# A change to a kernel

A Trainium2 kernel in raw Bass. Each change is traced through the code before it is run; then its result is given, and at the end why.

## The inputs

The reference program's inputs, by name, type and shape:

~~~text
L0_attn_x: float32 [1, 2048, 128]
L0_attn_Wqkv: float32 [128, 384]
L0_attn_bqkv: float32 [384]
L0_attn_Wout: float32 [128, 128]
L0_attn_bout: float32 [128]
L0_ffn_fast_b: float32 [16, 16]
L0_ffn_w_fc: float32 [512, 128]
L0_ffn_w_proj: float32 [128, 512]
L0_ffn_u: float32 [512, 16]
L0_ffn_v: float32 [16, 128]
L0_ffn_gate: float32 []
L1_attn_Wq: float32 [128, 128]
L1_attn_Wk: float32 [128, 128]
L1_attn_Wv: float32 [128, 128]
L1_attn_Wo: float32 [128, 128]
L1_ffn_wq: float32 [128, 128]
L1_ffn_wk: float32 [128, 128]
L1_ffn_wv: float32 [128, 128]
L1_ffn_wo: float32 [128, 128]
L1_ffn_w_router: float32 [128, 8]
L1_ffn_wg: float32 [8, 128, 384]
L1_ffn_wu: float32 [8, 128, 384]
L1_ffn_wd: float32 [8, 384, 128]
L1_ffn_g1: float32 [128]
L1_ffn_g2: float32 [128]
~~~

## The kernel

This version passes the check below. Parts that the changes do not touch are left out, as marked.

~~~python
from contextlib import ExitStack
import numpy as np
import concourse.bass as bass
from concourse import mybir
P = 128
S = 2048
T = S // P
H, D = 16, 8
HQ = 4
NQ = H // HQ
CH = 512
NC = S // CH
TC = CH // P
E = 8
# ... lines 15 to 18 left out
STACK = 8 * D
KROWS = 96
Q_PARTS = (0, 1, 2, 0, 1, 2, 0, 1)
K_PARTS = (0, 0, 0, 1, 1, 1, 2, 2)
SM_SCALE = float(1.0 / np.sqrt(D))
F32 = mybir.dt.float32
BF16 = mybir.dt.bfloat16
# ... lines 26 to 52 stand in the diff
    def then(self, ins):
        self.n += 1
        ins.then_inc(self.sem, 1)
        self.eng.wait_ge(self.sem, self.n)
class Core:
    def __init__(self, nc, ctx):
        self.nc, self.ctx = nc, ctx
    def sb(self, name, shape, dt=F32):
        return self.ctx.enter_context(self.nc.sbuf_tensor(name, shape, dt))
    def sem(self, name):
        return self.ctx.enter_context(self.nc.semaphore(name))
    def dram(self, name, shape, dt):
        return self.nc.dram_tensor(name, shape, dt, kind="Internal").ap()
def fresh(eng, value, most):
    if value is None or isinstance(value, int):
# ... lines 68 to 71 left out
def wait_apart(eng, sem, value, ticks):
    eng.wait_ge(sem, value)
    eng.sem_inc(ticks, 1)
def load(nc, core, tag, pairs):
    landed = core.sem(f"{tag}_landed")
    with nc.Block() as block:
        @block.sync
        def _(sp):
            for dst, src in pairs[0::2]:
                sp.dma_start(dst, src).then_inc(landed, 16)
            sp.wait_ge(landed, 16 * len(pairs))
        @block.scalar
        def _(act):
            for dst, src in pairs[1::2]:
                act.dma_start(dst, src).then_inc(landed, 16)
def constants(nc, core, c):
    made = core.sem("const_made")
    with nc.Block() as block:
# ... lines 90 to 95 stand in the diff
            ch.then(pool.affine_select(out=c["ident"][:], in_=c["ident"][:], compare_op=ALU.not_equal, fill=1.0,
                                       base=0, pattern=[[-1, P]], channel_multiplier=1))
            ch.then(pool.affine_select(out=c["identb"][:], in_=c["identb"][:], compare_op=ALU.not_equal, fill=1.0,
                                       base=0, pattern=[[-1, P]], channel_multiplier=1))
            ch.then(pool.affine_select(out=c["future"][:], in_=c["future"][:], compare_op=ALU.is_ge, fill=MASKED,
                                       base=0, pattern=[[-1, P]], channel_multiplier=1))
def norm_transpose(nc, core, ps, ident, tag, src, tok, cols, rms_gain=None, eps=1e-5):
# ... lines 103 to 107 left out
    chain = core.sem(f"{tag}_chain")
    var_ready, root_ready = core.sem(f"{tag}_var"), core.sem(f"{tag}_root")
    tok_ready, transposed, moved = core.sem(f"{tag}_tok"), core.sem(f"{tag}_tr"), core.sem(f"{tag}_moved")
    with nc.Block() as block:
        @block.vector
        def _(dve):
            ch = Chain(dve, chain)
# ... lines 115 to 136 left out
        def _(act):
            act.wait_ge(var_ready, 1)
            act.activation(root[:], var[:], ACT.Sqrt).then_inc(root_ready, 1)
            for n in range(NC):
                act.wait_ge(transposed, n + 1)
                act.copy(cols[:, n * CH:(n + 1) * CH], ps[:, n, :]).then_inc(moved, 1)
        @block.tensor
        def _(pe):
            for t in range(T):
                pe.wait_ge(tok_ready, t + 1)
                ins = pe.transpose(ps[:, t // TC, (t % TC) * P:(t % TC + 1) * P], tok[:, t, :], ident[:])
                if t % TC == TC - 1:
                    ins.then_inc(transposed, 1)
# ... lines 150 to 155 left out
def project_values(pe, ps, cols, wv, ready, free, v):
    for n in range(NC):
        for i in range(TC):
            t = n * TC + i
            ins = pe.matmul(ps[:, 4 + n, i * P:(i + 1) * P], cols[:, t * P:(t + 1) * P], wv, start=True, stop=True)
        ins.then_inc(ready, 1)
def qkv_plain(nc, core, ps, tag, cols, wqkv, bias, bias_v, values, parts_dram):
# ... lines 163 to 166 left out
    mm, moved, chain = core.sem(f"{tag}_mm"), core.sem(f"{tag}_moved"), core.sem(f"{tag}_chain")
    vmm, kb, split, stored = core.sem(f"{tag}_vmm"), core.sem(f"{tag}_kb"), core.sem(f"{tag}_split"), core.sem(f"{tag}_stored")
    with nc.Block() as block:
        @block.tensor
        def _(pe):
            for x in range(2):
                for n in range(NC):
                    if x:
                        pe.wait_ge(moved, n + 1)
                    pe.matmul(ps[:, n, :], wqkv[:, x * P:(x + 1) * P], cols[:, n * CH:(n + 1) * CH],
                              start=True, stop=True).then_inc(mm, 1)
            project_values(pe, ps, cols, wqkv[:, 2 * P:3 * P], vmm, None, None)
        @block.scalar
        def _(act):
            act.wait_ge(kb, 1)
            for x in range(2):
                for n in range(NC):
                    act.wait_ge(mm, x * NC + n + 1)
                    act.activation(flat[:, x, n * CH:(n + 1) * CH], ps[:, n, :], ACT.Identity,
                                   bias=(biask[:] if x else bias[:, 0:1]),
                                   scale=(SM_SCALE if x else 1.0)).then_inc(moved, 1)
        @block.vector
        def _(dve):
            ch = Chain(dve, chain)
            dve.tensor_scalar(biask[:], bias[:, 1:2], SM_SCALE, None, ALU.mult).then_inc(kb, 1)
            for x in range(2):
                dve.wait_ge(moved, NC * (x + 1))
                split_parts(dve, ch, flat[:, x, :], parts[:, x], rest[:]).then_inc(split, 1)
            for n in range(NC):
                dve.wait_ge(vmm, n + 1)
                dve.tensor_tensor(values[:, n * TC:(n + 1) * TC, :],
                                  ps[:, 4 + n, :].rearrange("p (a b) -> p a b", a=TC),
                                  bias_v[:].rearrange("p (o b) -> p o b", o=1).to_broadcast([P, TC, P]), ALU.add)
        @block.sync
        def _(sp):
            for x in range(2):
                sp.wait_ge(split, x + 1)
                sp.dma_start(parts_dram[x].rearrange("a p t -> p a t"), parts[:, x]).then_inc(stored, 16)
            sp.wait_ge(stored, 32)
def qkv_rope(nc, core, ps, tag, cols, wq, wqr, wk, wkr, wv, cos, sin, values, finish, k_scale, parts_dram=None,
             out=None):
    flat = out if out is not None else core.sb(f"{tag}_qk", [P, 2, S])
    turn = core.sb(f"{tag}_turn", [P, S])
    mm, used, chain = core.sem(f"{tag}_mm"), core.sem(f"{tag}_used"), core.sem(f"{tag}_chain")
# ... lines 211 to 213 left out
    with nc.Block() as block:
        @block.tensor
        def _(pe):
            for x, (w, wr) in enumerate(((wq, wqr), (wk, wkr))):
                for n in range(NC):
                    u = x * NC + n
                    if u >= 2:
                        pe.wait_ge(used, 2 * (u - 1))
                    for y, ww in enumerate((w, wr)):
                        ins = pe.matmul(ps[:, 2 * (u % 2) + y, :], ww, cols[:, n * CH:(n + 1) * CH],
                                        start=True, stop=True)
                    ins.then_inc(mm, 1)
            project_values(pe, ps, cols, wv, vmm, None, None)
        @block.vector
        def _(dve):
            ch = Chain(dve, chain)
            for x in range(2):
                s = k_scale if x else 1.0
                for n in range(NC):
# ... lines 233 to 237 left out
                    dve.scalar_tensor_tensor(out=turn[:, sl], in0=ps[:, 2 * (u % 2) + 1, :], scalar=s,
                                             in1=sin[:, sl], op0=ALU.mult, op1=ALU.mult).then_inc(used, 1)
                dve.wait_ge(used, 2 * NC * (x + 1))
                ch.then(dve.tensor_tensor(flat[:, x, :], flat[:, x, :], turn[:], ALU.add))
                if finish == "relu":
                    ch.then(dve.tensor_scalar(flat[:, x, :], flat[:, x, :], 0.0, None, ALU.max))
                else:
                    split_parts(dve, ch, flat[:, x, :], parts[:, x], turn[:]).then_inc(split, 1)
                    dve.wait_ge(split, x + 1)
        @block.scalar
        def _(act):
            for n in range(NC):
                act.wait_ge(vmm, n + 1)
                act.copy(values[:, n * TC:(n + 1) * TC, :],
                         ps[:, 4 + n, :].rearrange("p (a b) -> p a b", a=TC)).then_inc(vmoved, 1)
        if parts_dram is not None:
            @block.sync
            def _(sp):
                for x in range(2):
                    sp.wait_ge(split, x + 1)
# ... lines 258 to 271 stand in the diff
    nothing = core.sb(f"{tag}_nothing", [P, 8])
    qs2 = qs[:].rearrange("p a h t -> p (a h t)")
    ks2 = ks[:].rearrange("p a h t -> p (a h t)")
    ctx2 = ctxu[:].rearrange("p a t -> p (a t)")
    QB = HQ * S
# ... lines 277 to 286 stand in the diff
            dve.memset(ctxu[:, 0, :], 1.0)
            dve.memset(vq[:], 0.0).then_inc(prepared, 1)
            dve.wait_ge(prepared, 1)
            dve.memset(vq[:, :, :, D:D + 1], 1.0)
    staged = core.sem(f"{tag}_staged")
    v_placed = core.sem(f"{tag}_v_placed")
    a_scored = core.sem(f"{tag}_a_scored")
    a_free = core.sem(f"{tag}_a_free")
    neg_ready = core.sem(f"{tag}_neg_ready")
    chain = core.sem(f"{tag}_chain")
    rows_ready = core.sem(f"{tag}_rows_ready")
    max_stored = core.sem(f"{tag}_max_stored")
    max_loaded = core.sem(f"{tag}_max_loaded")
# ... lines 300 to 302 left out
    pv_done = core.sem(f"{tag}_pv_done")
# ... lines 304 to 308 left out
    with nc.Block() as block:
        @block.sync
        def _(sp):
            def stage(j, buf):
                for x, (stack, which) in enumerate(((qs2, Q_PARTS), (ks2, K_PARTS))):
                    for r, part in enumerate(which):
                        sp.dma_start(
                            stack[r * D:(r + 1) * D, bass.ds(buf * QB, QB)].rearrange("d (h t) -> d h t", h=HQ),
                            parts_dram[x, part, bass.ds(j * HQ * D, HQ * D), :].rearrange("(h d) t -> d h t", h=HQ)
# ... lines 318 to 330 stand in the diff
                             ctx2[D:P:32, bass.ds(j * S, S)]).then_inc(den_out, 16)
                sp.wait_ge(den_out, j * 16 + 16)
                sp.dma_start(dens[:], den_dram[bass.ds(j, 1)].rearrange("o g (a b) -> (o g a) b", b=HQ * S // P)
                             ).then_inc(den_in, 16)
                sp.wait_ge(rden_made, j + 1)
                sp.dma_start(rden_dram[bass.ds(j, 1)].rearrange("o g (a b) -> (o g a) b", b=HQ * S // P),
                             rdens[:]).then_inc(rden_out, 16)
                sp.wait_ge(rden_out, j * 16 + 16)
                sp.wait_ge(scaled, j + 1)
# ... lines 340 to 379 stand in the diff
                ins.then_inc(a_scored, 1)
            def scores(j, buf, k, heads):
                cq, t = GROUPS[k]
                skip = max(0, t - TC * cq) * P
                for g in heads:
                    pe.wait_ge(exped, j * HQ * NG + HQ * k + g + 1)
                    pe.matmul(ps[:, B0 + g, skip:CH], ks2[0:KROWS, bass.ds(buf * QB + g * S + t * P, P)],
                              qs2[0:KROWS, bass.ds(buf * QB + g * S + cq * CH + skip, CH - skip)],
                              start=True, stop=True).then_inc(b_scored, 1)
            def product(j, k):
                cq, t = GROUPS[k]
                skip = max(0, t - TC * cq) * P
                pe.wait_ge(exped, j * HQ * NG + HQ * k + 2 * HQ)
                if k in DIAG:
                    pe.wait_ge(masked, j * len(DIAG) + DIAG.index(k) + 1)
                if t == 0:
                    pe.wait_ge(ctx_moved, j * NC + cq + 1)
                for g in range(HQ):
                    ins = pe.matmul(ps[32 * g:32 * g + 32, O0, skip:CH], vq[:, t, g, :],
                                    probs[:, k % RING, g, skip:CH], start=(t == 0), stop=(k == LAST[cq]),
                                    skip_group_check=True)
# ... lines 401 to 432 stand in the diff
                for k, (cq, t) in enumerate(GROUPS):
                    skip = max(0, t - TC * cq) * P
                    act.wait_ge(pv_done, j * NG + k + 1)
                    for g in range(HQ):
                        act.wait_ge(b_scored, j * HQ * NG + HQ * k + g + 1)
                        act.activation(probs[:, k % RING, g, skip:CH], ps[:, B0 + g, skip:CH],
                                       ACT.Exp).then_inc(exped, 1)
            with act.Fori(0, NQ) as j:
                body(j)
        @block.gpsimd
        def _(pool):
            def mask(j, n):
                k = DIAG[n]
                cq, t = GROUPS[k]
                skip = (t - TC * cq) * P
                tri = probs[:, k % RING, :, skip:skip + P]
                wait_apart(pool, exped, j * HQ * NG + HQ * k + 2 * HQ, ticks_pool)
                pool.affine_select(out=tri, in_=tri, compare_op=ALU.is_ge, fill=0.0, base=0,
                                   pattern=[[0, HQ], [1, P]], channel_multiplier=-1).then_inc(masked, 1)
            def scale(j):
                pool.wait_ge(rden_in, j * 64 + 64)
                ctx = ctx2[:, bass.ds(j * S, S)]
                pool.tensor_tensor(ctx, ctx, rrows[:], ALU.mult).then_inc(scaled, 1)
            pool.memset(nothing[:, 0:1], 0.0).then_inc(scaled, 1)
            with pool.Fori(0, NQ) as j:
                for n in range(len(DIAG)):
                    mask(j, n)
                    if n == 3 * TC - 1:
                        scale(j)
            scale(NQ)
        @block.vector
        def _(dve):
            def place_values(j):
# ... lines 466 to 494 stand in the diff
                dve.tensor_copy(ctx2[:, bass.ds(j * S + S + cq * CH, CH)], ps[:, O0, :]
                                ).then_inc(ctx_moved, 1)
# ... lines 497 to 524 stand in the diff
    with nc.Block() as block:
        @block.tensor
        def _(pe):
            for n in range(NC):
                for i in range(TC):
                    t = n * TC + i
                    for q in range(NQ):
                        ins = pe.matmul(ps[:, n, i * P:(i + 1) * P], ctxu[:, 1 + q, t * P:(t + 1) * P], wo[:, q, :],
                                        start=(q == 0), stop=(q == NQ - 1))
                ins.then_inc(done, 1)
        @block.vector
        def _(dve):
            for n in range(NC):
                dve.wait_ge(done, n + 1)
                sl = slice(n * TC, (n + 1) * TC)
                dve.tensor_tensor(out[:, sl, :], ps[:, n, :].rearrange("p (a b) -> p a b", a=TC), base[:, sl, :],
                                  ALU.add).then_inc(chain, 1)
def ffn0_weights(nc, core, ps, ident, w_fc, w_proj, fbT, v, uT, gate, fcT, projT):
    G = F0 // P
    sums = core.sb("f0_sums", [P, G + 1])
# ... lines 545 to 549 left out
    chain, made, small = core.sem("f0_chain"), core.sem("f0_made"), core.sem("f0_small")
    turned, m1_moved, lowrank = core.sem("f0_turned"), core.sem("f0_m1_moved"), core.sem("f0_lowrank")
    wide = [w_fc[:].rearrange("p a b -> p (a b)"), w_proj[:]]
    with nc.Block() as block:
# ... lines 554 to 583 left out
        def _(pe):
            pe.matmul(ps[0:RANK, 2, 0:P], fbT[:], v[:], start=True, stop=True).then_inc(small, 1)
            for x in range(2):
                for g in range(G):
                    pe.wait_ge(made, x * G + g + 1)
                    ins = pe.transpose(ps[:, x, g * P:(g + 1) * P], tern[:, x, g * P:(g + 1) * P], ident[:])
            ins.then_inc(turned, 1)
            pe.wait_ge(m1_moved, 1)
            pe.matmul(ps[:, 3, :], m1[:], uT[:], start=True, stop=True).then_inc(lowrank, 1)
def ffn0(nc, core, ps, cols, fcT, projT, acc):
    G = F0 // P
    relu = core.sb("ffn0_relu", [P, 2, G, CH])
    up, relued, squared, down, added = (core.sem(f"ffn0_{n}") for n in ("up", "relued", "squared", "down", "added"))
    with nc.Block() as block:
        @block.tensor
        def _(pe):
            for n in range(NC + 1):
# ... lines 601 to 606 left out
                if n:
# ... lines 608 to 611 left out
                    for i in range(TC):
                        for g in range(G):
                            ins = pe.matmul(ps[:, 4 + m % 2, i * P:(i + 1) * P], relu[:, m % 2, g, i * P:(i + 1) * P],
                                            projT[:, g, :], start=(g == 0), stop=(g == G - 1))
                    ins.then_inc(down, 1)
        @block.scalar
        def _(act):
            for n in range(NC):
                if n >= 2:
                    act.wait_ge(down, n - 1)
                for g in range(G):
                    act.wait_ge(up, n * G + g + 1)
                    act.activation(relu[:, n % 2, g, :], ps[:, g, :], ACT.Relu).then_inc(relued, 1)
# ... lines 625 to 636 left out
def linear_attention(nc, core, ps, ident, qk, values, wo, blocks, acc):
# ... lines 638 to 646 left out
    turned, moved, summed, chain, weights, applied, normed, projected, ones_made, added = (core.sem(f"la_{n}") for n in names)
    with nc.Block() as block:
        @block.tensor
        def _(pe):
            for t in range(T):
                ins = pe.transpose(ps[:, t // TC, (t % TC) * P:(t % TC + 1) * P], qk[:, 1, t * P:(t + 1) * P], ident[:])
                if t % TC == TC - 1:
                    ins.then_inc(turned, 1)
# ... lines 655 to 660 left out
            ins.then_inc(summed, 1)
            pe.wait_ge(weights, 1)
            for n in range(NC):
# ... lines 664 to 666 left out
                pe.matmul(ps[:, 7, :], vk[:], qk[:, 0, n * CH:(n + 1) * CH], start=True, stop=True).then_inc(applied, 1)
            for n in range(NC):
# ... lines 669 to 672 left out
                ins.then_inc(projected, 1)
        @block.scalar
        def _(act):
            for n in range(NC):
                act.wait_ge(turned, n + 1)
                act.copy(ktok[:, n * TC:(n + 1) * TC, :],
                         ps[:, n, :].rearrange("p (a b) -> p a b", a=TC)).then_inc(moved, 1)
# ... lines 680 to 698 left out
def route(nc, core, ps, cols, w_router, order, combine):
    shape = [P, T, E]
    logits, left, pick, first, second, ex = (core.sb(f"rt_{n}", shape) for n in
                                             ("logits", "left", "pick", "first", "second", "ex"))
# ... lines 703 to 706 left out
    scored, chain, shifted, exped = core.sem("rt_scored"), core.sem("rt_chain"), core.sem("rt_shifted"), core.sem("rt_exped")
    def wide(x):
        return x[:].rearrange("p (t o) -> p t o", o=1).to_broadcast(shape)
    with nc.Block() as block:
        @block.tensor
        def _(pe):
            for t in range(T):
                ins = pe.matmul(ps[:, 0, t * E:(t + 1) * E], cols[:, t * P:(t + 1) * P], w_router[:], start=True, stop=True)
            ins.then_inc(scored, 1)
# ... lines 716 to 738 left out
        def _(act):
            act.wait_ge(shifted, 1)
            act.activation(ex[:], ex[:], ACT.Exp).then_inc(exped, 1)
def experts(nc, core, ps, cols, wg, wu, wd, combine, acc):
# ... lines 743 to 752 left out
    with nc.Block() as block:
# ... lines 754 to 756 left out
        def _(pe):
# ... lines 758 to 772 left out
            def down_product(e, half, n):
# ... lines 774 to 777 left out
                for i in range(TC):
                    for h in range(HC):
                        ins = pe.matmul(ps[:, 4 + n % 2, i * P:(i + 1) * P], act_[:, n % 2, h, i * P:(i + 1) * P],
                                        wdn[:, h * P:(h + 1) * P], start=(h == 0), stop=(h == HC - 1))
                ins.then_inc(down, 1)
# ... lines 783 to 787 left out
        def _(sp):
            with sp.Fori(0, E // 2) as pair:
                e = pair * 2
                for half in range(2):
                    sp.wait_ge(down, e * NC + NC * (half + 1))
                    wgn, wun, wdn = weights(half)
                    one = bass.ds(e + half, 1)
                    sp.dma_start(wgn, wg[one].rearrange("o d h -> (o d) h")).then_inc(w_placed[half], 16)
                    sp.dma_start(wun, wu[one].rearrange("o d h -> (o d) h")).then_inc(w_placed[half], 16)
# ... lines 797 to 799 left out
        def _(act):
            with act.Fori(0, E // 2) as pair:
                e = pair * 2
                for u in range(2 * W_UNIT):
                    act.wait_ge(gu, e * W_UNIT + u + 1)
                    act.wait_ge(mixed, e * W_UNIT + u + 1)
                    act.activation(silu[:, u % 2, :], ps[:, 2 * (u % 2), :], ACT.Silu).then_inc(silued, 1)
        @block.vector
        def _(dve):
            def add(e, half, n):
                d = half * NC + n
                dve.wait_ge(down, e * NC + d + 1 + 2 * NC)
                for i in range(TC):
                    t = n * TC + i
                    ins = dve.scalar_tensor_tensor(out=acc[:, t, :], in0=ps[:, 4 + n % 2, i * P:(i + 1) * P],
                                                   scalar=combine2[:, bass.ds(e * T + half * T + t, 1)],
                                                   in1=acc[:, t, :], op0=ALU.mult, op1=ALU.add)
                ins.then_inc(added, 1)
# ... lines 818 to 823 left out
            with dve.Fori(0, E // 2) as pair:
# ... lines 825 to 833 left out
                                              ALU.mult).then_inc(mixed, 1)
                        if n:
                            add(e, half, n - 1)
                    add(e, half, NC - 1)
def build(nc, a, out):
    with ExitStack() as outer:
# ... lines 840 to 853 stand in the diff
        def quad_rows(wo, dst):
            return [(dst[32 * g:32 * g + D, :, :], wo.rearrange("(q g d) n -> g d q n", q=NQ, g=HQ)[g])
                    for g in range(HQ)]
        def zero(tag, tensors):
            z = core.sem(f"{tag}_zero")
            with nc.Block() as block:
                @block.vector
                def _(dve):
                    for t in tensors:
# ... lines 863 to 869 stand in the diff
            constants(nc, core, c)
            with ExitStack() as early:
                e0 = Core(nc, early)
                wqkv, bias, bias_v = e0.sb("wqkv", [P, 3 * P]), e0.sb("bias", [P, 2]), e0.sb("bias_v", [P, P])
                w_fc, w_proj = e0.sb("w_fc", [P, F0 // P, P]), e0.sb("w_proj", [P, F0])
                fbT, v, uT, gate = e0.sb("fbT", [RANK, RANK]), e0.sb("v", [RANK, P]), e0.sb("uT", [RANK, F0]), e0.sb("gate", [P, 1])
                fcT, projT = e0.sb("fcT", [P, F0]), e0.sb("projT", [P, F0 // P, P])
                load(nc, core, "l0", [
                    (x[:], tokens(a["x"])), (wqkv[:], a["Wqkv"]),
                    (bias[:], a["bqk"]), (bias_v[:], a["bv"].partition_broadcast(P)),
                    (bout[:], a["bout"].partition_broadcast(P)),
                    (w_fc[:], a["w_fc"].rearrange("(g p) d -> p g d", p=P)), (w_proj[:], a["w_proj"]),
# ... lines 882 to 888 stand in the diff
                    @block.vector
                    def _(dve):
# ... lines 891 to 903 stand in the diff
                e1 = Core(nc, early)
                wl = e1.sb("wl", [P, 6, P])
                wf = e1.sb("wf", [P, 5, P])
                g1 = e1.sb("g1", [P, P])
                cos, sin = e1.sb("cos", [P, S]), e1.sb("sin", [P, S])
                blocks = e1.sb("blocks", [P, P])
                load(nc, w1, "l1", [
                    *[(wl[:, i, :], a[n]) for i, n in enumerate(("Wq", "Wq_turned", "Wk", "Wk_turned", "Wv", "Wo"))],
                    *[(wf[:, i, :], a[n]) for i, n in enumerate(("wq", "wq_turned", "wk", "wk_turned", "wv"))],
                    (g1[:], a["g1"].partition_broadcast(P)), (blocks[:], a["blocks"]),
                    (cos[:], a["cos_pairs"]), (sin[:], a["sin_pairs"]), *quad_rows(a["wo"], wo)])
                norm_transpose(nc, e1, ps, ident, "n1", x, xn, cols)
                with ExitStack() as lin:
                    l1 = Core(nc, lin)
                    qk = l1.sb("la_qk", [P, 2, S])
                    qkv_rope(nc, l1, ps, "pl", cols, *(wl[:, i, :] for i in range(5)), cos, sin, values, "relu", 1.0, out=qk)
                    linear_attention(nc, l1, ps, ident, qk, values, wl[:, 5, :], blocks, x)
                load(nc, w1, "l2", [(cos[:], a["cos_halves"]), (sin[:], a["sin_halves"])])
# ... lines 922 to 927 stand in the diff
        with ExitStack() as ctx2:
            w2 = Core(nc, ctx2)
            w_router, g2 = w2.sb("w_router", [P, E]), w2.sb("g2", [P, P])
            order, combine = w2.sb("order", [P, T, E]), w2.sb("combine", [P, T, E])
            s = w2.sem("hid_added")
            load(nc, w2, "l3", [
                (w_router[:], a["w_router"]),
                (g2[:], a["g2"].partition_broadcast(P)), (order[:], a["order"].partition_broadcast(P))])
            norm_transpose(nc, w2, ps, ident, "n3", hid, xn, cols, rms_gain=g2, eps=1e-6)
            with nc.Block() as block:
                @block.vector
                def _(dve):
                    dve.tensor_tensor(x[:], x[:], hid[:], ALU.add).then_inc(s, 1)
            route(nc, w2, ps, cols, w_router, order, combine)
            experts(nc, w2, ps, cols, a["wg"], a["wu"], a["wd"], combine, x)
            stored = w2.sem("out_stored")
            with nc.Block() as block:
                @block.sync
                def _(sp):
                    sp.dma_start(tokens(out), x[:]).then_inc(stored, 16)
                    sp.wait_ge(stored, 16)
def shape_tables():
# ... lines 950 to 956 left out
    return {"cos_pairs": cos[head // 2], "sin_pairs": sin[head // 2] * sign_pairs,
            "cos_halves": cos[head % (D // 2)], "sin_halves": sin[head % (D // 2)] * sign_halves,
            "blocks": (np.arange(P)[:, None] // D == np.arange(P)[None] // D).astype(np.float32),
            "order": np.tile(E - np.arange(E, dtype=np.float32), (T, 1))}
# ... lines 961 to 989 left out
~~~

## The check

Each version is built for the chip and then run in the instruction-level simulator with its race detector on. The run must end, and the outputs must be finite and agree with the reference within bounds. A version can fail by a data race, a semaphore race, a deadlock, NaN or inf, wrong values, a read of memory that it has not written, or a refusal by the build. The simulator fills memory that was never written with NaN and refuses most reads of bytes that still belong to an earlier tile.

## Change 1, to the kernel above

~~~diff
--- before.py
+++ after.py
@@ -26,27 +26,45 @@
 ALU = mybir.AluOpType
 ACT = mybir.ActivationFunctionType
 AX = mybir.AxisListType
+PAIR_OF_ONES = float(np.array([0x3F803F80], np.uint32).view(np.float32)[0])
 FLOOR = -3.0e38
 MASKED = -1.0e30
 GROUPS = [(c, t) for c in range(NC) for t in range(TC * (c + 1))]
 NG = len(GROUPS)
 DIAG = [k for k, (c, t) in enumerate(GROUPS) if t >= TC * c]
 LAST = [max(k for k, (c, t) in enumerate(GROUPS) if c == cc) for cc in range(NC)]
-UNITS = [(g, i, kc) for g in range(HQ) for i in range(T) for kc in range(i // TC + 1)]
-NU = len(UNITS) + 2
-A_FROM, A_PER = 5, 5
-A_TAIL = A_FROM + (len(UNITS) + A_PER - 1) // A_PER + 1
-STAGED = 16 * (len(Q_PARTS) + len(K_PARTS) + 1)
 ALONE, PAIRED = 6, 3
 RING = 4
-assert A_TAIL < NG and NG % RING == 0 and NU % ALONE == 0
-def first_pass_share(step):
-    if step == A_TAIL:
-        return [NU - 2, NU - 1]
-    a = (step - A_FROM) * A_PER
-    return [u for u in range(a, a + A_PER) if 0 <= u < len(UNITS)]
+def first_pass_order():
+    order, late = [], []
+    for cq in range(NC):
+        for n, (g, i, kc) in enumerate((g, i, kc) for g in range(HQ) for i in range(TC) for kc in range(cq + 1)):
+            if n == 4:
+                order += late
+            order.append(("max", cq, g, i, kc))
+        late = [("turn", cq)]
+    return order + late
+UNITS = first_pass_order()
+NU = len(UNITS)
+LEAD = 45
+RATE = 6
+def first_pass_steps():
+    steps = [[] for _ in range(NG)]
+    for u in range(LEAD, NU - 1):
+        steps[(u - LEAD) // RATE].append((0, u))
+    k = (NU - 2 - LEAD) // RATE + 1
+    steps[k].append((0, NU - 1))
+    left = NG - 1 - k
+    for u in range(LEAD):
+        steps[k + 1 + u * left // LEAD].append((1, u))
+    return steps
+STEPS = first_pass_steps()
+STAGED = 16 * (len(Q_PARTS) + len(K_PARTS) + 1)
+assert NG % RING == 0
 def first_bank(u, alone):
     return u % (ALONE if alone else PAIRED)
+def first_free(u):
+    return u + 1 + (1 if u < NU % PAIRED else 0)
 class Chain:
     def __init__(self, eng, sem):
         self.eng, self.sem, self.n = eng, sem, 0
@@ -90,6 +108,8 @@
         @block.gpsimd
         def _(pool):
             ch = Chain(pool, made)
+            for name, word in (("qs", 0.0), ("ks", PAIR_OF_ONES)):
+                ch.then(pool.memset(c[name][STACK:KROWS].rearrange("p a h t -> p (a h t)").bitcast(F32), word))
             ch.then(pool.memset(c["ident"][:], 0.0))
             ch.then(pool.memset(c["identb"][:], 0.0))
             ch.then(pool.memset(c["future"][:], 0.0))
@@ -258,14 +278,14 @@
                     sp.dma_start(parts_dram[x].rearrange("a p t -> p a t"), parts[:, x]).then_inc(stored, 16)
                 sp.wait_ge(stored, 32)
 def attention(nc, core, ps, tag, parts_dram, values, c, ctxu, scratch):
-    qs = core.sb(f"{tag}_qs", [P, 2, HQ, S], BF16)
-    ks = core.sb(f"{tag}_ks", [P, 2, HQ, S], BF16)
+    qs, ks = c["qs"], c["ks"]
     probs = core.sb(f"{tag}_probs", [P, RING, HQ, CH])
     vq = core.sb(f"{tag}_vq", [P, T, HQ, 32])
-    part_max = core.sb(f"{tag}_pmax", [P, HQ * T, NC])
-    neg_max = core.sb(f"{tag}_nmax", [P, HQ * T])
-    max_parts = core.sb(f"{tag}_mparts", [P, 2, HQ * T], BF16)
-    max_rows = core.sb(f"{tag}_mrows", [HQ * T, 2, P], BF16)
+    RC = HQ * TC
+    part_max = core.sb(f"{tag}_pmax", [P, NC, RC, NC])
+    neg_max = core.sb(f"{tag}_nmax", [P, NC, RC])
+    max_parts = core.sb(f"{tag}_mparts", [P, NC, 2, RC], BF16)
+    max_rows = core.sb(f"{tag}_mrows", [2 * RC, NC, P], BF16)
     dens = core.sb(f"{tag}_dens", [P, HQ * S // P])
     rdens = core.sb(f"{tag}_rdens", [P, HQ * S // P])
     rrows = core.sb(f"{tag}_rrows", [P, S])
@@ -277,10 +297,6 @@
     max_dram, den_dram, rden_dram = scratch
     prepared, ticks, ticks_pool = core.sem(f"{tag}_prepared"), core.sem(f"{tag}_ticks"), core.sem(f"{tag}_ticks_pool")
     with nc.Block() as block:
-        @block.gpsimd
-        def _(pool):
-            pool.memset(qs2[STACK:KROWS, :], 0.0)
-            pool.memset(ks2[STACK:KROWS, :], 1.0)
         @block.vector
         def _(dve):
             dve.memset(part_max[:], FLOOR)
@@ -318,13 +334,14 @@
                         ).then_inc(staged, 16)
                 sp.dma_start(qs2[STACK:STACK + 2, bass.ds(buf * QB, QB)],
                              qs2[STACK + 2:STACK + 4, bass.ds(buf * QB, QB)]).then_inc(staged, 16)
-            def maxima(j, buf):
-                sp.wait_ge(rows_ready, j * 2 + 2)
-                sp.dma_start(max_dram[bass.ds(j, 1)].rearrange("o a r q -> (o r) a q"),
-                             max_rows[:]).then_inc(max_stored, 16)
-                sp.wait_ge(max_stored, j * 16 + 16)
-                sp.dma_start(qs2[STACK:STACK + 2, bass.ds(buf * QB, QB)],
-                             max_dram[bass.ds(j, 1)].rearrange("o a r q -> (o a) (r q)")).then_inc(max_loaded, 16)
+            def maxima(j, buf, cq):
+                sp.wait_ge(rows_ready, j * NC + cq + 1)
+                sp.dma_start(max_dram[bass.ds(j, 1), cq].rearrange("o r q -> (o r) q"),
+                             max_rows[:, cq, :]).then_inc(max_stored, 16)
+                sp.wait_ge(max_stored, j * 16 * NC + 16 * (NC + cq + 1))
+                sp.dma_start(qs[STACK:STACK + 2, bass.ds(buf, 1), :, cq * CH:(cq + 1) * CH],
+                             max_dram[bass.ds(j, 1), cq].rearrange("o (a g i) q -> a o g (i q)", a=2, g=HQ)
+                             ).then_inc(max_loaded, 16)
             def normalise(j):
                 sp.wait_ge(ctx_moved, j * NC + 1)
                 sp.dma_start(den_dram[bass.ds(j, 1)].rearrange("o g t -> (o g) t"),
@@ -340,40 +357,43 @@
                 for g in range(HQ):
                     sp.dma_start(rrows[32 * g:32 * g + 32, :],
                                  rden_dram[bass.ds(j, 1), g, :].to_broadcast([32, S])).then_inc(rden_in, 16)
+            def body(j, ahead):
+                maxima(j, j % 2, 1)
+                if ahead:
+                    sp.wait_ge(pv_done, j * NG + RING)
+                    stage(j + 1, (j + 1) % 2)
+                normalise(j)
+                maxima(j, j % 2, 2)
+                maxima(j, j % 2, 3)
+                if ahead:
+                    maxima(j + 1, (j + 1) % 2, 0)
             stage(0, 0)
-            sp.wait_ge(staged, STAGED)
-            stage(1, 1)
-            maxima(0, 0)
-            with sp.Fori(0, NQ - 2) as j:
-                normalise(j)
-                maxima(j + 1, (j + 1) % 2)
-                sp.wait_ge(pv_done, j * NG + NG + RING)
-                sp.wait_ge(staged, (j + 2) * STAGED)
-                stage(j + 2, j % 2)
-            normalise(NQ - 2)
-            maxima(NQ - 1, (NQ - 1) % 2)
-            normalise(NQ - 1)
+            maxima(0, 0, 0)
+            with sp.Fori(0, NQ - 1) as j:
+                body(j, True)
+            body(NQ - 1, False)
             normalise(NQ)
         @block.tensor
         def _(pe):
             def first_unit(j, buf, u, alone):
+                kind, cq = UNITS[u][:2]
                 bank = first_bank(u, alone)
                 if alone:
                     if u >= ALONE:
                         pe.wait_ge(a_free, u - ALONE + 1 + PAIRED)
-                elif u >= len(UNITS):
-                    wait_apart(pe, a_free, j * NU + u + 1, ticks)
+                elif kind == "turn":
+                    wait_apart(pe, a_free, j * NU + first_free(u), ticks)
                 else:
-                    pe.wait_ge(a_free, j * NU + u + 1)
-                if u >= len(UNITS):
-                    wait_apart(pe, neg_ready, j + 1, ticks)
-                    pe.transpose(ps[0:HQ * T, bank, 0:P // 2].bitcast(BF16), max_parts[:, u - len(UNITS), :],
-                                 c["identb"][:]).then_inc(a_scored, 1)
+                    pe.wait_ge(a_free, j * NU + first_free(u))
+                if kind == "turn":
+                    wait_apart(pe, neg_ready, j * NC + cq + 1, ticks)
+                    pe.transpose(ps[0:2 * RC, bank, 0:P // 2].bitcast(BF16),
+                                 max_parts[:, cq].rearrange("p a r -> p (a r)"), c["identb"][:]).then_inc(a_scored, 1)
                     return
-                g, i, kc = UNITS[u]
-                diagonal = kc == i // TC
-                w = P * (i % TC + 1) if diagonal else CH
-                ins = pe.matmul(ps[:, bank, 0:w], qs2[0:KROWS, bass.ds(buf * QB + g * S + i * P, P)],
+                _, _, g, i, kc = UNITS[u]
+                diagonal = kc == cq
+                w = P * (i + 1) if diagonal else CH
+                ins = pe.matmul(ps[:, bank, 0:w], qs2[0:KROWS, bass.ds(buf * QB + g * S + cq * CH + i * P, P)],
                                 ks2[0:KROWS, bass.ds(buf * QB + g * S + kc * CH, w)], start=True, stop=not diagonal)
                 if diagonal:
                     ins = pe.matmul(ps[:, bank, w - P:w], c["identb"][:], c["future"][:], start=False, stop=True)
@@ -401,32 +421,36 @@
                 ins.then_inc(pv_done, 1)
             def first_pass_alone():
                 pe.wait_ge(staged, STAGED)
-                for u in range(NU):
+                for u in range(LEAD):
                     first_unit(0, 0, u, True)
-            def both_passes(jb, ja, bufb, bufa):
-                pe.wait_ge(max_loaded, jb * 16 + 16)
-                pe.wait_ge(v_placed, jb + 1)
+                pe.wait_ge(a_free, LEAD + PAIRED)
+            def both_passes(j, bufb, bufa, ahead):
+                pe.wait_ge(v_placed, j + 1)
+                entered = False
                 for k in range(NG):
                     bufb, bufa = fresh(pe, bufb, 1), fresh(pe, bufa, 1)
-                    share = first_pass_share(k) if ja is not None else []
-                    if share and k == A_FROM:
-                        pe.wait_ge(staged, (ja + 1) * STAGED)
+                    share = [(n, u) for n, u in STEPS[k] if ahead or not n]
                     def some(n):
-                        for u in share[:n]:
-                            first_unit(ja, bufa, u, False)
+                        for on, u in share[:n]:
+                            first_unit(j + on, bufa if on else bufb, u, False)
                         del share[:n]
-                    for heads in ((0,), (1,), (2, 3)):
+                    if share and share[0][0] and not entered:
+                        pe.wait_ge(staged, (j + 2) * STAGED)
+                        entered = True
+                    if GROUPS[k][1] == 0:
+                        pe.wait_ge(max_loaded, j * 16 * NC + 16 * (GROUPS[k][0] + 1))
+                    for heads in ((0,), (1,), (2,), (3,)):
                         some(1)
-                        scores(jb, bufb, k, heads)
+                        scores(j, bufb, k, heads)
                     some(1)
                     if k:
-                        product(jb, k - 1)
+                        product(j, k - 1)
                     some(len(share))
-                product(jb, NG - 1)
+                product(j, NG - 1)
             first_pass_alone()
             with pe.Fori(0, NQ - 1) as j:
-                both_passes(j, j + 1, j % 2, (j + 1) % 2)
-            both_passes(NQ - 1, None, (NQ - 1) % 2, None)
+                both_passes(j, j % 2, (j + 1) % 2, True)
+            both_passes(NQ - 1, (NQ - 1) % 2, None, False)
         @block.scalar
         def _(act):
             def body(j):
@@ -466,29 +490,29 @@
                 dve.tensor_copy(vq[:, :, :, 0:D],
                                 values[:].rearrange("p t (q d) -> p q t d", d=HQ * D)[:, bass.ds(j, 1)]
                                 .rearrange("p o t (h d) -> p (o t) h d", h=HQ)).then_inc(v_placed, 1)
-            def first_unit(j, first, u):
+            def first_unit(j, alone, u):
+                kind, cq = UNITS[u][:2]
+                bank = first_bank(u, alone)
                 dve.wait_ge(a_scored, j * NU + u + 1)
-                bank = first_bank(u, first)
-                if u >= len(UNITS):
-                    x = u - len(UNITS)
-                    if not first and x == 0:
-                        dve.wait_ge(max_stored, j * 16)
-                    dve.tensor_copy(max_rows[:, x, :], ps[0:HQ * T, bank, 0:P // 2].bitcast(BF16)
+                if kind == "turn":
+                    dve.wait_ge(max_stored, j * 16 * NC + 16 * (cq + 1))
+                    dve.tensor_copy(max_rows[:, cq, :], ps[0:2 * RC, bank, 0:P // 2].bitcast(BF16)
                                     ).then_inc(rows_ready, 1)
-                    dve.wait_ge(rows_ready, j * 2 + x + 1)
+                    dve.wait_ge(rows_ready, j * NC + cq + 1)
                     dve.memset(nothing[:, 1:2], 0.0).then_inc(a_free, 1)
                     return
-                g, i, kc = UNITS[u]
-                w = P * (i % TC + 1) if kc == i // TC else CH
-                dve.tensor_reduce(part_max[:, g * T + i, kc:kc + 1], ps[:, bank, 0:w], AX.X,
+                _, _, g, i, kc = UNITS[u]
+                w = P * (i + 1) if kc == cq else CH
+                dve.tensor_reduce(part_max[:, cq, g * TC + i, kc:kc + 1], ps[:, bank, 0:w], AX.X,
                                   ALU.max).then_inc(a_free, 1)
-                if u == len(UNITS) - 1:
-                    dve.wait_ge(a_free, j * NU + len(UNITS) + PAIRED)
-                    dve.tensor_reduce(neg_max[:], part_max[:], AX.X, ALU.max, negate=True).then_inc(chain, 1)
-                    dve.wait_ge(chain, j * 2 + 1)
-                    dve.tensor_copy(max_parts[:, 0, :], neg_max[:]).then_inc(chain, 1)
-                    dve.wait_ge(chain, j * 2 + 2)
-                    dve.tensor_tensor(max_parts[:, 1, :], neg_max[:], max_parts[:, 0, :],
+                if (g, i, kc) == (HQ - 1, TC - 1, cq):
+                    dve.wait_ge(a_free, j * NU + u + 1 + PAIRED)
+                    dve.tensor_reduce(neg_max[:, cq, :], part_max[:, cq], AX.X, ALU.max, negate=True
+                                      ).then_inc(chain, 1)
+                    dve.wait_ge(chain, j * 2 * NC + 2 * cq + 1)
+                    dve.tensor_copy(max_parts[:, cq, 0, :], neg_max[:, cq, :]).then_inc(chain, 1)
+                    dve.wait_ge(chain, j * 2 * NC + 2 * cq + 2)
+                    dve.tensor_tensor(max_parts[:, cq, 1, :], neg_max[:, cq, :], max_parts[:, cq, 0, :],
                                       ALU.subtract).then_inc(neg_ready, 1)
             def move_context(j, cq):
                 dve.wait_ge(pv_done, j * NG + LAST[cq] + 1 + RING)
@@ -497,28 +521,29 @@
             def reciprocals(j):
                 dve.wait_ge(den_in, j * 16 + 16)
                 dve.reciprocal(rdens[:], dens[:]).then_inc(rden_made, 1)
-            def body(jb, ja):
+            def body(j, ahead):
                 for k in range(NG):
                     for cq in range(NC - 1):
                         if k == LAST[cq] + 2:
-                            move_context(jb, cq)
-                    if k == A_FROM + 1:
-                        reciprocals(jb)
-                    if ja is not None:
-                        for u in first_pass_share(k):
-                            first_unit(ja, False, u)
-                move_context(jb, NC - 1)
+                            move_context(j, cq)
+                    if k == 3:
+                        reciprocals(j)
+                    for n, u in STEPS[k]:
+                        if ahead or not n:
+                            first_unit(j + n, False, u)
+                move_context(j, NC - 1)
             dve.memset(nothing[:, 2:3], 0.0).then_inc(a_free, PAIRED)
             dve.memset(nothing[:, 3:4], 0.0).then_inc(exped, HQ)
             dve.memset(nothing[:, 4:5], 0.0).then_inc(pv_done, RING)
             dve.memset(nothing[:, 5:6], 0.0).then_inc(ctx_moved, 1)
+            dve.memset(nothing[:, 6:7], 0.0).then_inc(max_stored, 16 * NC)
             place_values(0)
-            for u in range(NU):
+            for u in range(LEAD):
                 first_unit(0, True, u)
             with dve.Fori(0, NQ - 1) as j:
-                body(j, j + 1)
+                body(j, True)
                 place_values(j + 1)
-            body(NQ - 1, None)
+            body(NQ - 1, False)
             reciprocals(NQ)
 def project_context(nc, core, ps, tag, ctxu, wo, base, out):
     done, chain = core.sem(f"{tag}_done"), core.sem(f"{tag}_read")
@@ -840,14 +865,15 @@
         core = Core(nc, outer)
         ps = outer.enter_context(nc.psum_tensor("psum", [P, 8, CH], F32))
         c = {"ident": core.sb("ident", [P, P]), "identb": core.sb("identb", [P, P], BF16),
-             "future": core.sb("future", [P, P], BF16)}
+             "future": core.sb("future", [P, P], BF16),
+             "qs": core.sb("qs", [P, 2, HQ, S], BF16), "ks": core.sb("ks", [P, 2, HQ, S], BF16)}
         ident = c["ident"]
         x = core.sb("x", [P, T, P])
         xn = core.sb("xn", [P, T, P])
         cols = core.sb("cols", [P, S])
         values = core.sb("values", [P, T, P])
         parts_dram = core.dram("parts", (2, 3, P, S), BF16)
-        scratch = [[core.dram(f"maxima{n}", (NQ, 2, HQ * T, P), BF16), core.dram(f"sums{n}", (NQ + 1, HQ, S), F32),
+        scratch = [[core.dram(f"maxima{n}", (NQ, NC, 2 * HQ * TC, P), BF16), core.dram(f"sums{n}", (NQ + 1, HQ, S), F32),
                     core.dram(f"rsums{n}", (NQ + 1, HQ, S), F32)] for n in range(2)]
         def tokens(ap):
             return ap.rearrange("(t p) d -> p t d", p=P)
@@ -863,7 +889,6 @@
                         dve.memset(t[:], 0.0).then_inc(z, 1)
         with ExitStack() as ctx0:
             w0 = Core(nc, ctx0)
-            ctxu = w0.sb("ctx0", [P, NQ + 1, S])
             wo = w0.sb("wo0", [P, NQ, P])
             bout = w0.sb("bout", [P, P])
             zero("z0", [wo])
@@ -882,7 +907,8 @@
                     (fbT[:], a["fast_bT"]), (v[:], a["v"]), (uT[:], a["uT"]), (gate[:], a["gate"].partition_broadcast(P)),
                     *quad_rows(a["Wout"], wo)])
                 norm_transpose(nc, e0, ps, ident, "n0", x, xn, cols)
-                qkv_plain(nc, e0, ps, "p0", cols, wqkv, bias, bias_v, values, parts_dram)
+                with ExitStack() as proj:
+                    qkv_plain(nc, Core(nc, proj), ps, "p0", cols, wqkv, bias, bias_v, values, parts_dram)
                 ffn0_weights(nc, e0, ps, ident, w_fc, w_proj, fbT, v, uT, gate, fcT, projT)
                 b = core.sem("bout_added")
                 with nc.Block() as block:
@@ -891,13 +917,13 @@
                         for t in range(T):
                             dve.tensor_tensor(x[:, t, :], x[:, t, :], bout[:], ALU.add).then_inc(b, 1)
                 ffn0(nc, e0, ps, cols, fcT, projT, x)
+            ctxu = w0.sb("ctx0", [P, NQ + 1, S])
             with ExitStack() as att:
                 attention(nc, Core(nc, att), ps, "a0", parts_dram, values, c, ctxu, scratch[0])
             project_context(nc, w0, ps, "o0", ctxu, wo, x, x)
         hid = core.sb("hid", [P, T, P])
         with ExitStack() as ctx1:
             w1 = Core(nc, ctx1)
-            ctxu = w1.sb("ctx1", [P, NQ + 1, S])
             wo = w1.sb("wo1", [P, NQ, P])
             zero("z1", [wo])
             with ExitStack() as early:
@@ -922,6 +948,7 @@
                 norm_transpose(nc, e1, ps, ident, "n2", xn, hid, cols, rms_gain=g1, eps=1e-6)
                 qkv_rope(nc, e1, ps, "pf", cols, *(wf[:, i, :] for i in range(5)), cos, sin, values, "split", SM_SCALE,
                          parts_dram=parts_dram)
+            ctxu = w1.sb("ctx1", [P, NQ + 1, S])
             with ExitStack() as att:
                 attention(nc, Core(nc, att), ps, "a1", parts_dram, values, c, ctxu, scratch[1])
             project_context(nc, w1, ps, "o1", ctxu, wo, xn, hid)
~~~

### Trace

1. Hunks in order.
   - Constants: `UNITS` is now chunk-ordered, with `LEAD`, `RATE`, `STEPS`, `first_free` and `PAIR_OF_ONES`.
   - `constants`: Pool memsets rows 64..95 of `qs`/`ks`.
   - `attention` buffers: `qs`/`ks` come from `c`; `part_max`, `neg_max`, `max_parts`, `max_rows` are re-shaped. The per-attention Pool memset is gone.
   - Sync: `maxima(j, buf, cq)`, a new `body`; the explicit `staged` waits are gone.
   - PE: new unit kinds, `max_loaded` per chunk, steps spread over two rounds.
   - DVE: the mirror of that, `reciprocals` at k 3, and `max_stored` preloaded with 64.
   - `build`: `qs`/`ks` outermost, `max_dram` shape, a `proj` scope, `ctxu` allocated later.

2. Unit table. The chunks give 16, 32, 48 and 64 maxima, plus four turns: NU = 164. Turn 0 is u 20, turn 1 is 53, turn 2 is 102, turn 3 is 163. Chunk ends are u 15, 48, 97, 162. Steps: u 45..162 go to (u-45)//6 = 0..19; u 163 goes to 20; left = 19; u 0..44 of the next round go to 21..39. All 40 lists are in range. PE and DVE walk the same `STEPS[k]` in the same order, filtered by the same `ahead or not n`.

3. Bank reuse across a round. 164 % 3 = 2, so banks do not continue cyclically. Unit 0 of the next round uses bank 0, last used by u 162, so it needs 163 frees of the old round. With the initial 3, that is j*164+2 for the new j. `first_free(0)` gives 2. Unit 1 uses bank 1, last used by 163: it needs j*164+3, and gets 3. Unit 2 uses bank 2, last used by 161: it needs +1, and gets +3. From u 3 on, u+1 is exact. The alone phase waits `u - ALONE + 1 + PAIRED` = u-2, exactly the free of u-6. Then `pe.wait_ge(a_free, LEAD + PAIRED)` = 48 clears banks 0..5 before the passes share PSUM. No bank collision follows.

4. Is a chunk's maximum complete? `part_max[:, cq, g * TC + i, kc:kc + 1]` lies in [P,4,16,4], and columns kc > cq hold `FLOOR`. At `(HQ - 1, TC - 1, cq)` DVE waits `a_free` for its own last reduce. The chain waits are 8j+2cq+1 and +2, with two increments per chunk. `neg_ready` reaches 4j+cq+1, the value PE waits for. The next round's `max_parts` write follows DVE's wait on the turn's `a_scored`. These accesses are ordered.

5. Turn shapes. The input is [128, 32] bf16; the output is `ps[0:32, bank, 0:64]` as 128 bf16. Runs are even and aligned, so the Trainium skill's PSUM page (transposes of 2-byte elements written as whole words) is satisfied. DVE copies into `max_rows[:, cq, :]`, [32,128]. Store row r = a*16+g*4+i. The load splits `(a g i)` with a=2, g=4, i=4, into destination [2,1,4,512]. Element counts and order match `r = g*TC+i`. Steps of the non-partition dims stay inside the partition's row.

6. Contents of rows 64..95. In fp32 view each row is 8192 words: 0.0 for `qs` and 0x3F803F80 for `ks`, which is two bf16 ones. Pool writes them before any attention. `stage` writes 0..63 and copies zero rows 66:68 to 64:66, so maxima left from an earlier round or layer are cleared. Nothing printed writes 66..95 later. Chunk cq's maxima land after its first pass, and later chunks read other query columns, still zero. No stale value enters a maximum.

7. `max_stored`. It starts at 64 by the DVE memset. After store (j,cq) it is 64+64j+16(cq+1), which is exactly sync's wait. DVE waits 64j+16(cq+1), meaning the store of (j-1,cq). In round 0 the thresholds 16..64 are met by the preload. Can the first DMA increment meet threshold 16 instead? Its store needs `rows_ready`, produced after that very wait; no.

8. `max_loaded`. Could load (j,1) satisfy the wait meant for (j,0)? PE waits 64j+16 at k 0, and turn 1 is in step 1, later on PE. Turn 2 (step 9) follows the wait at k 4, turn 3 (step 20) the one at k 12. Turn 0 of the next round, u 20, is in 21 + 380//45 = 29, after k 24. Each load is therefore issued only after the previous one was observed.

9. Removed `sp.wait_ge(staged, ...)`. Is stage(1,1) ordered after stage(0,0)? `maxima(0, 0, 0)` needs `rows_ready` 1, which needs PE units, which needed `staged` >= 272. In the loop, PE waits `(j + 2) * STAGED` at step 21 before turn 0 of j+1, and sync passes that turn's `rows_ready` before the next stage. Buffer reuse waits `pv_done` j*40+4, all products of earlier rounds, which follow their scores, first pass and loads. The removed waits are covered transitively.

10. Deadlock search, round j. Sync's first act is maxima(j,1): DVE turn 1 in step 1. Then `pv_done` j*40+4 and `ctx_moved` 4j+1 come from the earlier round. DVE at k 3 waits `den_in`, and sync needs nothing from DVE past step 1 to produce it. `scaled` j+1 comes from scale(j-1), whose `rden_in` was already issued. PE at k 4 needs load (j,1), at k 12 turn 2 of step 9, at k 24 turn 3 of step 20: all earlier.
    - Middle trip: PE step 5 product(4) waits `ctx_moved` 4j+2. DVE does that move at k 5, before its own step 5 units, and product(3) was issued in PE step 4.
    - The same holds at k 13 and k 25.
    - Last round: `ahead` is false and u 45..163 still run; `normalise(NQ)` waits 17 moves, 1+16.
    No cycle.

11. DMA into `qs` beside PE reads. Load (j,1) writes columns 512..1023 of each head while PE scores chunk 0 reads 0..511: the bytes are disjoint. First-pass reads of chunk 2 are disjoint too. `ks` is untouched by these loads.

12. `reciprocals` moved earlier: `rdens` is rewritten after `den_in` of j, and sync issues that after `rden_out` of j-1. `vq` is replaced after `move_context(j, NC - 1)`. Both ordered.

13. Space in bytes. Second attention: outer 107520 with `hid`, `wo1` 2048, `ctxu` 40960, attention 52256 (32768+8192+8192 plus small ones): 202784 of about 212992. That is the old total to within small buffers. The early part of layer 1 grew by 65536-40960 = 24576: known base 132608, plus 49152 if the split projection holds `flat`, `turn` and three bf16 parts per side = 181760. Allocations in `norm_transpose` and `linear_attention` are left out, so about 31 KiB remains for two normalisations. It fits unless each holds about two full token buffers. Layer 0 early is helped by the `proj` scope. The total cannot be closed.

14. Weighing. The counts, banks, waits and shapes all close. The riskiest new access is the per-chunk load into `qs[STACK:STACK + 2, ...]` while both passes run, closed by `pe.wait_ge(max_loaded, j * 16 * NC + 16 * (GROUPS[k][0] + 1))` and the step placement of the turns. The residual risk is SBUF space in the unseen allocations. The forecast is that the version passes.

Verdict before the run: it passes the check (chance of passing: 80 in 100).

### Result

The version passed the check.

## Why change 1 passed

A near version failed with a data race:

~~~text
RaceCondition: Serialization hazard (Pool instruction with Q7 core 0 writing SBUF partitions 64-79 then Pool instruction with Q7 core 4 writing SBUF partitions 64-79): the earlier instruction is Pool instruction #6 and engine Pool is only synchronized with Pool instructions through #4 when the current instruction issues; two Q7 cores both reading, or both writing, the same 16 SBUF partitions at the same time can corrupt data and hang the Pool engine (seen on trn2 hardware). Make the Pool engine wait for the earlier instruction's completion before it issues the current one.
Earlier instruction:
[cut]
~~~

From that version to this one:

~~~diff
--- before.py
+++ after.py
@@ -110,5 +110,5 @@
             ch = Chain(pool, made)
             for name, word in (("qs", 0.0), ("ks", PAIR_OF_ONES)):
-                pool.memset(c[name][STACK:KROWS].rearrange("p a h t -> p (a h t)").bitcast(F32), word)
+                ch.then(pool.memset(c[name][STACK:KROWS].rearrange("p a h t -> p (a h t)").bitcast(F32), word))
             ch.then(pool.memset(c["ident"][:], 0.0))
             ch.then(pool.memset(c["identb"][:], 0.0))
~~~

The easiest place to break is the start of `constants`. The two new memsets cover `[STACK:KROWS]`, partitions 64 to 95, and `pool.memset(c["ident"][:], 0.0)` follows them over all 128.

With Q7 cores counted from the operand's start partition, core 0 writes 64-79 in each new memset and core 4 writes 64-79 in the `ident` memset. The tensors differ, but the deciding rule, from the message, concerns partitions: two Q7 cores both writing the same 16 partitions at once is a hazard. The Trainium skill's GPSIMD page adds that consecutive Pool instructions are no barrier between cores.

In this version `ch.then(pool.memset(c[name][STACK:KROWS]` closes it: `then` increments `made` and makes Pool wait for that count before its next instruction.

The near version differs only in lacking `ch.then` there. Its message names core 0 then core 4 on partitions 64-79, with instruction #6 not waited for. The pair is likely the `ks` memset and the `ident` memset. The `qs` and `ks` memsets share a start, so each core keeps its own partitions between them.

On a chip. No chip run of this version is shown, and a pass in the simulator leaves that open.

The trace in hindsight. The forecast was right. The steps on counts, banks and waits (2 to 12) carried it. The deciding line was never weighed: step 6 says "Pool writes them before any attention" and checks values and 8192 words, but not which core writes which partitions nor the `ident` memset that follows. Step 14 names the `qs` load as the riskiest access. Step 13 rested on left-out allocations in `norm_transpose` and `linear_attention`. The result settles that doubt: the build found the space.

To carry over. When a Pool instruction starting at a non-zero partition is placed before one with another start, check that Pool waits for the first to complete, even when the tensors differ.
